# A change to a kernel

A Trainium2 kernel in raw Bass. Each change is traced through the code before it is run; then its result is given, and at the end why.

## The inputs

From the reference program:

~~~python
kernel_name = 'mk_dlrm_tower_d1_rec_r8_2b36f3'
~~~

The reference program's inputs, by name, type and shape:

~~~text
dense_ctx: float32 [2048, 16]
ids: int32 [2048, 16]
tbl_0: float32 [1250, 256]
tbl_1: float32 [12500, 256]
tbl_2: float32 [1000, 256]
tbl_3: float32 [12500, 256]
tbl_4: float32 [1250, 256]
tbl_5: float32 [1250, 256]
tbl_6: float32 [12500, 256]
tbl_7: float32 [12500, 256]
tbl_8: float32 [1000, 256]
tbl_9: float32 [12500, 256]
tbl_10: float32 [1250, 256]
tbl_11: float32 [12500, 256]
tbl_12: float32 [1250, 256]
tbl_13: float32 [12500, 256]
tbl_14: float32 [1000, 256]
tbl_15: float32 [1000, 256]
W_top1: float32 [64, 512]
b_top1: float32 [512]
W_top2: float32 [512, 256]
b_top2: float32 [256]
W_top3: float32 [256, 1]
L0_rec_Ws: float32 [3, 16, 256]
L0_rec_bs: float32 [3, 16]
~~~

## The kernel

This version passes the check below. Parts that the changes do not touch are left out, as marked.

~~~python
from contextlib import ExitStack
import numpy as np
# ... lines 3 to 9 stand in the diff
ACT = mybir.ActivationFunctionType
AX = mybir.AxisListType
VOCABS = [1250, 12500, 1000, 12500, 1250, 1250, 12500, 12500, 1000, 12500, 1250, 12500, 1250, 12500, 1000, 1000]
P = 128
BATCH = 2048
F = 16
E = 256
EC = E // P
ROWS = P // F
TILES = BATCH // ROWS
PAIR = 2
STEPS = TILES // PAIR
GROUPS = BATCH // P
PER = STEPS // GROUPS
TILES_G = PAIR * PER
BLOCKS = PAIR * EC * ROWS
WRAP = F + F // 2
SHIFTS = F // 2
PAIRS = SHIFTS * F + F // 2
SUM_COLS = PAIR * PAIRS
J = 4
R = P // J
G4 = F // 4
DENSE = 16
HID1, HID2 = 512, 256
H1, H2 = HID1 // P, HID2 // P
EMB_RING = 8
EMB_T_RING = 16
PRODS_RING = 3
# ... lines 39 to 46 stand in the diff
FOLD = (14, 19)
REDUCE = (16, 20)
RELU_ADD = 19
# ... lines 50 to 53 left out
LAST, PREV = GROUPS - 1, GROUPS - 2
ROUND_AT = {PER * g + ROUNDS[k] + q: (k, g, q) for g in range(GROUPS) for k in range(2) for q in range(TURNS)
            if PER * g + ROUNDS[k] + q < STEPS}
END_ROUNDS = [(0, LAST, 0), (1, PREV, 0), (0, LAST, 1), (1, PREV, 1), (1, LAST, 0), (1, LAST, 1)]
ROUND_NO = {of: n for n, of in enumerate([ROUND_AT[s] for s in sorted(ROUND_AT)] + END_ROUNDS)}
SIDE_ORDER = sorted([(PER * g + at, what, g) for g in range(GROUPS) for what, at in
# ... lines 60 to 65 stand in the diff
    return g if rest == 0 and 0 <= g < GROUPS else None
# ... lines 67 to 73 stand in the diff
        def sb(name, shape, dt=FP32):
            return ctx.enter_context(nc.sbuf_tensor(name, shape, dt))
        def ps(name, shape):
            return ctx.enter_context(nc.psum_tensor(name, shape, FP32))
        def sem(name):
            return ctx.enter_context(nc.semaphore(name))
        emb = sb("emb", [P, EMB_RING, PAIR * E])
        emb_t = sb("emb_t", [P, EMB_T_RING, BLOCKS * WRAP])
        prods = sb("prods", [P, PRODS_RING, BLOCKS * PAIRS])
        relu0 = sb("relu0", [P, 2, PAIR, PAIRS - F])
# ... lines 84 to 93 stand in the diff
        w_sb = sb("w_sb", [P, EC, 2, 2 * F])
# ... lines 95 to 110 stand in the diff
        sample_sb = sb("sample_sb", [P, R])
        fold_sb = sb("fold_sb", [P, R])
        h0 = sb("h0", [P, 2, P])
        w1_sb = sb("w1_sb", [2 * CAT, HID1])
        w2_sb = sb("w2_sb", [P, H1, HID2])
        w3_sb = sb("w3_sb", [P, H2])
        b_cols = sb("b_cols", [P, H1 + H2])
        h1 = sb("h1", [P, 2, HID1])
        h2 = sb("h2", [P, 2, HID2])
        y_sb = sb("y_sb", [P, GROUPS])
        turn_ps = ps("turn_ps", [P, 2, PAIR * E])
        sum_ps = ps("sum_ps", [P, 2, 512])
        outer_ps = ps("outer_ps", [P, J, 512])
        SIDE = slice(SUM_COLS + F, SUM_COLS + F + P)
# ... lines 125 to 138 stand in the diff
        emb_t_first = sem("emb_t_first")
        prods_first = sem("prods_first")
        turned = sem("turned")
# ... lines 142 to 150 left out
        z0_taken = sem("z0_taken")
        proj_done = sem("proj_done")
        proj_ready = sem("proj_ready")
        z_wide_ready = [sem(f"z_wide_ready{k}") for k in range(2)]
# ... lines 155 to 160 stand in the diff
        h1_done = sem("h1_done")
        h1_ready = sem("h1_ready")
        h2_done = sem("h2_done")
# ... lines 164 to 168 left out
        zeros_out = sem("zeros_out")
        z_out = sem("z_out")
        z_wide_in = sem("z_wide_in")
# ... lines 172 to 178 stand in the diff
            if earlier:
                kind, n = earlier[-1]
                done, count = {"z0": (z0_taken, n + 1), "z_t": (h0_ready, n + 1), "h2a": (h2_ready, H2 * n + 1),
                               "h2b": (h2_ready, H2 * n + 2), "y": (y_ready, n + 1)}[kind]
                eng.wait_ge(done, count)
        def turned_rows(k):
            if k in (2, 3):
                return outer_ps[:, k - 2, :]
            return turn_ps[:, k % 2, :]
# ... lines 188 to 193 left out
        def multiply(eng, k, b0, b1, own, done):
# ... lines 195 to 197 left out
            every = own.rearrange("p n (u f) -> p n u f", u=1).broadcast_to([P, b1 - b0, SHIFTS - 1, F])
            out = prod_blocks(k)[:, b0:b1, F:SHIFTS * F].rearrange("p n (s f) -> p n s f", f=F)
            eng.tensor_tensor(out, every, shifted, ALU.mult).then_inc(done, 1)
        block = ctx.enter_context(nc.Block())
# ... lines 202 to 219 stand in the diff
            sp.dma_start(b_cols[:, 0:H1], b_cols1).then_inc(top_in, 16)
            sp.dma_start(b_cols[:, H1:], b_cols2).then_inc(top_in, 16)
            sp.wait_ge(zeros_ready, 1)
            for n in range(2):
                sp.dma_start(z_spread_dram[n], z_wide[:, 0, :, :].rearrange("p q n -> p (q n)")).then_inc(zeros_out, 16)
            for g in range(LAST):
                z = z_spread_dram[g % 2]
                sp.wait_ge(zeros_out, 2 * 16)
# ... lines 228 to 234 stand in the diff
                sp.dma_start(z_wide[:, 0, :, :].rearrange("p q n -> p (q n)"), z).then_inc(z_wide_in, 16)
            sp.wait_ge(y_ready, GROUPS - 1)
            sp.dma_start(y_out, y_sb[:]).then_inc(y_stored, 16)
# ... lines 238 to 244 stand in the diff
                if k < STEPS:
                    if t == 0:
                        at_least(pool, turned, k - EMB_RING + 1)
                    rows = rows_sb[:, PAIR * k + t:PAIR * k + t + 1].bitcast(UINT32)
                    nc.gpsimd.indirect_dma_start(
                        out=emb[:, k % EMB_RING, t * E:(t + 1) * E], out_offset=None, in_=tables,
                        in_offset=bass.IndirectOffsetOnAxis(ap=rows, axis=0)).then_inc(
                            gathered_first if (k, t) == (0, 0) else gathered[k % EMB_RING], 16)
            def half_shift(k):
                if k < STEPS:
# ... lines 255 to 259 left out
                    nc.gpsimd.tensor_tensor(prod_blocks(k)[:, :, SHIFTS * F:], x[:, :, 0:SHIFTS], x[:, :, SHIFTS:F],
                                            ALU.mult).then_inc(prods_other[k % PRODS_RING], 1)
# ... lines 262 to 265 left out
            def z0_spread(g):
                pool.wait_ge(z0_ready, g + 1)
                at_least(pool, z0_done, g)
                z = z0_rows[:, g % 2, :].rearrange("p (q j u) -> p j q u", j=J, u=1).broadcast_to([P, J, G4, ROWS])
                m = row_sb[:].rearrange("p (a b r) -> p a b r", a=1, b=1).broadcast_to([P, J, G4, ROWS])
                nc.gpsimd.tensor_tensor(z0_diag[:].rearrange("p (j q r) -> p j q r", j=J, q=G4), z, m,
                                        ALU.mult).then_inc(diag_ready, 1)
            def z_spread(g):
# ... lines 274 to 280 stand in the diff
                                        ALU.mult).then_inc(z_wide_ready[1], 1)
            for k in range(LEAD):
# ... lines 283 to 285 left out
            pool.wait_ge(later_in, N_LATER * 16)
            for slot in range(-1, STEPS):
# ... lines 288 to 291 left out
                if (g := group_at(slot, Z0_DIAG)) is not None:
                    z0_spread(g)
                if (g := group_at(slot, Z_BUILD)) is not None:
                    z_spread(g)
            z_spread(PREV)
        @block.vector
        def _(dve):
            dve.wait_ge(ids_in, 16)
            most, offset = (ids_sb[:, TILES + n:TILES + n + 1].bitcast(FP32) for n in range(2))
            nc.vector.tensor_scalar(rows_sb[:, 0:FIRST_ROWS], ids_sb[:, 0:FIRST_ROWS], 0.0, most, ALU.max, ALU.min).then_inc(setup, 1)
            nc.vector.tensor_scalar(rows_sb[:, FIRST_ROWS:], ids_sb[:, FIRST_ROWS:TILES], 0.0, most, ALU.max, ALU.min).then_inc(setup, 1)
            dve.wait_ge(setup, 1)
# ... lines 304 to 330 stand in the diff
                    first = 0
                    if k == 0:
                        first = BLOCKS // PAIR
                        dve.wait_ge(emb_t_first, 2)
                        multiply(nc.vector, k, 0, first, first_tile().rearrange("p (n f) -> p n f", f=F), prods_first)
                    dve.wait_ge(emb_t_ready, 2 * (k + 1))
                    at_least(dve, sums_done, k - PRODS_RING + 1)
                    multiply(nc.vector, k, first, vector_blocks(k), own[:, first:vector_blocks(k), :], prods_dve)
            def finish0(g):
                dve.wait_ge(relu0_ready, 3 * PER * (g + 1))
                at_least(dve, diag_ready, g - 1)
                nc.vector.tensor_reduce(z0_rows[:, g % 2, :], own0[:, g % 2, :, :], AX.X, ALU.add).then_inc(z0_ready, 1)
            def turn_proj(g):
                dve.wait_ge(proj_done, g + 1)
                if g >= PT_RING:
                    dve.wait_ge(outer_done, ROUND_NO[1, g - PT_RING, TURNS - 1] + 1)
                nc.vector.transpose(proj_b[:, g % PT_RING, :].rearrange("p (f m) -> p f m", f=F),
                                    outer_ps[:, PROJ_BANK, :].rearrange("p (s f) -> p f s", f=F)).then_inc(proj_ready, 1)
            def relu_add(g):
                n = ROUND_NO[1, g, 1]
# ... lines 351 to 364 stand in the diff
                z = z0_rows[:, LAST % 2, :].rearrange("p (q j u) -> p j q u", j=J, u=1).broadcast_to([P, J, G4, ROWS])
                m = row_sb[:].rearrange("p (a b r) -> p a b r", a=1, b=1).broadcast_to([P, J, G4, ROWS])
                nc.vector.tensor_tensor(z0_diag[:].rearrange("p (j q r) -> p j q r", j=J, q=G4), z, m,
                                        ALU.mult).then_inc(diag_ready, 1)
            def z_spread_last(k, z):
                m = sample_sb[:].rearrange("p (q r a) -> p q r a", q=1, a=1)
                nc.vector.tensor_tensor(z_wide[:, k, :, :].rearrange("p q (r a) -> p q r a", a=4),
                                        z.rearrange("p (q u a) -> p q u a", q=G4, u=1).broadcast_to([P, G4, R, 4]),
                                        m.broadcast_to([P, G4, R, 4]), ALU.mult).then_inc(z_wide_ready[k], 1)
# ... lines 374 to 393 stand in the diff
                    finish0(g)
                if (g := group_at(slot, TURN_P)) is not None:
# ... lines 396 to 420 stand in the diff
            nc.vector.tensor_copy(h0[:, LAST % 2, :], sum_ps[:, 0, 0:P]).then_inc(h0_ready, 1)
            relu_hidden1_odd(LAST, sum_ps[:, 1, :])
        @block.scalar
        def _(act):
# ... lines 425 to 431 stand in the diff
                    old = k - EMB_T_RING
                    at_least(act, sums_done, old + 1)
                    at_least(act, proj_done, old // PER + 1)
                    src = turned_rows(k).rearrange("p (n f) -> p n f", f=F)
                    out = emb_blocks(k)
                    half = BLOCKS // PAIR if k == 0 else 0
                    nc.scalar.copy(out[:, half:, 0:F], src[:, half:, :]).then_inc(emb_t_ready, 1)
                    nc.scalar.copy(out[:, half:, F:WRAP], src[:, half:, 0:F // 2]).then_inc(emb_t_ready, 1)
            def take_first_tile():
                act.wait_ge(turned_first, 1)
                src = first_tile().rearrange("p (n f) -> p n f", f=F)
                out = emb_blocks(0)[:, 0:BLOCKS // PAIR, :]
                nc.scalar.copy(out[:, :, 0:F], src).then_inc(emb_t_first, 1)
                nc.scalar.copy(out[:, :, F:WRAP], src[:, :, 0:F // 2]).then_inc(emb_t_first, 1)
# ... lines 446 to 452 left out
            def relu_pairs(k):
                if k < STEPS:
                    g, i = divmod(k, PER)
                    act.wait_ge(sums_done, k + 1)
                    if i == 0:
                        at_least(act, z0_ready, g - 1)
                    for t in range(PAIR):
                        nc.scalar.activation(relu0[:, k % 2, t, :], sum_ps[:, k % 2, t * PAIRS + F:(t + 1) * PAIRS], ACT.Relu,
                                             bias=bias_twice[:, 0:1], scale=2.0,
                                             accum_out=own0[:, g % 2, PAIR * i + t, F:F + 1]).then_inc(relu0_ready, 1)
                    own = sum_ps[:, k % 2, 0:SUM_COLS].rearrange("p (t k) -> p t k", k=PAIRS)[:, :, 0:F]
                    nc.scalar.activation(own0[:, g % 2, PAIR * i:PAIR * (i + 1), 0:F], own, ACT.Relu,
                                         bias=bias_sb[:, 0:1]).then_inc(relu0_ready, 1)
# ... lines 466 to 473 stand in the diff
                nc.scalar.activation(h2[:, g % 2, i * P:(i + 1) * P], src, ACT.Relu,
                                     bias=b_cols[:, H1 + i:H1 + i + 1]).then_inc(h2_ready, 1)
# ... lines 476 to 486 stand in the diff
                    act.wait_ge(y_done, g + 1)
                    nc.scalar.copy(y_sb[:, g:g + 1], sum_ps[:, slot % 2, SUM_COLS + F:SUM_COLS + F + 1]).then_inc(y_ready, 1)
            def relu_hidden1(g):
                act.wait_ge(h1_done, g + 1)
                at_least(act, h2_done, H2 * (g - 1))
                for i in range(H1):
                    src = outer_ps[:, H1_BANK + i % 2, i // 2 * P:(i // 2 + 1) * P]
                    nc.scalar.activation(h1[:, g % 2, i * P:(i + 1) * P], src, ACT.Relu,
                                         bias=b_cols[:, i:i + 1]).then_inc(h1_ready, 1)
            def relu_hidden1_even(g, bank):
                act.wait_ge(h1_done, g + 1)
                act.wait_ge(h2_done, H2 * (g - 1))
                for i in (0, 2):
                    nc.scalar.activation(h1[:, g % 2, i * P:(i + 1) * P], bank[:, i // 2 * P:(i // 2 + 1) * P], ACT.Relu,
                                         bias=b_cols[:, i:i + 1]).then_inc(h1_ready, 1)
# ... lines 502 to 508 stand in the diff
                squares(k)
            for slot in range(STEPS):
                if slot == HIDDEN1 - 2:
                    act.wait_ge(top_in, N_TOP * 16)
                if slot - 1 in ROUND_AT and (ROUND_AT[slot - 1][0], ROUND_AT[slot - 1][2]) != (1, 1):
                    relu_round(*ROUND_AT[slot - 1])
                if (g := group_at(slot - 1, HIDDEN1)) is not None:
# ... lines 516 to 523 left out
                    take_side(slot, *SIDE_AT[slot])
                if slot != 1:
# ... lines 526 to 532 stand in the diff
            relu_half(0, LAST, 1, outer_ps[:, 0:2, :])
            relu_half(1, PREV, 1, turn_ps[:])
            relu_half(1, LAST, 0, outer_ps[:, 0:2, :])
            relu_half(1, LAST, 1, turn_ps[:])
            act.wait_ge(y_done, LAST - 1)
            nc.scalar.copy(y_sb[:, LAST - 2:LAST - 1], outer_ps[:, 2, 0:1]).then_inc(y_ready, 1)
            act.wait_ge(z_t_done, LAST)
            nc.scalar.copy(h0[:, PREV % 2, :], outer_ps[:, 1, 0:P]).then_inc(h0_ready, 1)
            relu_hidden1_even(PREV, outer_ps[:, 2, :])
            relu_hidden1_even(LAST, turn_ps[:, 1, :])
            relu_hidden2(PREV, 0, turn_ps[:, 0, 0:P])
            relu_hidden2(PREV, 1, outer_ps[:, 1, 0:P])
            relu_hidden2(LAST, 0, outer_ps[:, 0, 0:P])
            relu_hidden2(LAST, 1, outer_ps[:, 2, 0:P])
            act.wait_ge(y_done, GROUPS)
            nc.scalar.copy(y_sb[:, PREV:], sum_ps[:, 0, 0:2]).then_inc(y_ready, 1)
        @block.tensor
        def _(pe):
# ... lines 551 to 556 left out
            def turn(k):
                if k < STEPS:
# ... lines 559 to 565 left out
                    for i in range(PAIR * EC):
                        if (k, i) == (0, EC):
                            last.then_inc(turned_first, 1)
# ... lines 569 to 574 left out
                        last = nc.tensor.transpose(out[:, i * P:(i + 1) * P], emb[:, k % EMB_RING, i * P:(i + 1) * P],
                                                   ident_sb[:])
                    last.then_inc(turned, 1)
            def sum_pairs(k):
                if k < STEPS:
# ... lines 580 to 583 left out
                    pe.wait_ge(prods_other[k % PRODS_RING], N_OTHER * (k // PRODS_RING + 1))
                    x = prods[:, k % PRODS_RING, :].rearrange("p (t c r k) -> p c r t k", t=PAIR, c=EC, r=ROWS)
# ... lines 586 to 591 stand in the diff
                                    pe.wait_ge(outer_relu, ROUND_NO[1, g - 1, TURNS - 1] + 1)
                                last = nc.tensor.matmul(sum_ps[s * 2 * F:(s + 1) * 2 * F, k % 2, 0:SUM_COLS], w_sb[:, c, odd, :],
                                                        x[:, c, 2 * s + odd, :, :], start=c == 0 and odd == 0,
                                                        stop=c == EC - 1 and odd == 1)
                    last.then_inc(sums_done, 1)
# ... lines 597 to 603 stand in the diff
                    last = nc.tensor.matmul(out, w2_sb[:, a, i * P:(i + 1) * P], h1[:, g % 2, a * P:(a + 1) * P],
                                            start=a == 0, stop=a == H1 - 1)
                last.then_inc(h2_done, 1)
            def output(g, out):
                pe.wait_ge(h2_ready, H2 * (g + 1))
                for i in range(H2):
                    last = nc.tensor.matmul(out, h2[:, g % 2, i * P:(i + 1) * P], w3_sb[:, i:i + 1], start=i == 0, stop=i == H2 - 1)
                last.then_inc(y_done, 1)
            def side(slot, what, g):
# ... lines 613 to 615 left out
                if what == "z0":
                    pe.wait_ge(diag_ready, g + 1)
                    nc.tensor.matmul(sum_ps[:, slot % 2, SUM_COLS:SUM_COLS + F], z0_diag[:], own_sb[:],
                                     start=True, stop=True).then_inc(z0_done, 1)
                elif what == "z_t":
                    turn_features(g, sum_ps[:, slot % 2, SIDE])
                elif what in ("h2a", "h2b"):
                    pe.wait_ge(h1_ready, H1 * (g + 1))
                    hidden2(g, 0 if what == "h2a" else 1, sum_ps[:, slot % 2, SIDE])
                else:
                    output(g, sum_ps[:, slot % 2, SUM_COLS + F:SUM_COLS + F + 1])
# ... lines 627 to 660 stand in the diff
                                                                         a=2, t=PAIR, c=EC, r=ROWS)
                for c in range(EC):
                    for j in range(J):
                        last = nc.tensor.matmul(outer_ps[j * R:(j + 1) * R, PROJ_BANK, :], wp_sb[:, c, :],
                                                x[:, j // 2, j % 2, c, :, :, 0:F], start=c == 0, stop=c == EC - 1)
# ... lines 666 to 686 stand in the diff
                pe.wait_ge(end_relu_dve, n)
            def hidden1(g, banks):
                pe.wait_ge(h0_ready, g + 1)
                for i in range(H1):
                    rows = slice(i % 2 * CAT, (i % 2 + 1) * CAT)
                    last = nc.tensor.matmul(banks[i % 2][:, i // 2 * P:(i // 2 + 1) * P], w1_sb[rows, i * P:(i + 1) * P],
                                            h0[rows, g % 2, :], start=True, stop=True)
                last.then_inc(h1_done, 1)
# ... lines 695 to 697 left out
            pe.wait_ge(consts_in, N_CONSTS * 16)
            h1_banks = (outer_ps[:, H1_BANK, :], outer_ps[:, H1_BANK + 1, :])
# ... lines 700 to 707 stand in the diff
                    turn(3)
                    pe.wait_ge(prods_first, 1)
# ... lines 710 to 715 left out
                if slot == STEPS - 1:
                    pe.wait_ge(outer_relu, ROUND_NO[0, PREV, 1] + 1)
# ... lines 718 to 720 left out
                if (g := group_at(slot, PROJ)) is not None:
                    project(g)
                for k in range(2):
                    if (g := group_at(slot, FOLD[k])) is not None and (k, g) != (0, PREV):
                        fold(k, g)
                if slot in ROUND_AT:
                    outer_round(*ROUND_AT[slot])
                if (g := group_at(slot, HIDDEN1)) is not None and slot < STEPS - 1:
# ... lines 729 to 736 stand in the diff
            pe.wait_ge(relu0_ready, 3 * STEPS)
            pe.wait_ge(y_ready, LAST - 2)
            pe.wait_ge(diag_ready, GROUPS)
            nc.tensor.matmul(sum_ps[:, 1, SUM_COLS:SUM_COLS + F], z0_diag[:], own_sb[:], start=True, stop=True).then_inc(z0_done, 1)
            hidden2(LAST - 2, 1, turn_ps[:, 0, 0:P])
            pe.wait_ge(proj_ready, GROUPS)
            pe.wait_ge(z_ready[0], LAST)
            pe.wait_ge(z_wide_ready[0], 1)
            end_round(0, LAST, 0, outer)
            pe.wait_ge(z_wide_ready[1], LAST)
            pe.wait_ge(h2_ready, H2 * (LAST - 1))
            pe.wait_ge(z0_taken, GROUPS)
            end_round(1, PREV, 0, other)
            wait_end_relus(0, LAST, 0)
            end_round(0, LAST, 1, outer)
# ... lines 752 to 762 stand in the diff
            end_round(1, LAST, 1, other)
# ... lines 764 to 772 stand in the diff
            pe.wait_ge(h1_ready, H1 * (LAST - 1) + 2)
            pe.wait_ge(h1_ready_dve, 2)
            hidden2(PREV, 0, turn_ps[:, 0, 0:P])
            hidden1(LAST, (turn_ps[:, 1, :], sum_ps[:, 1, :]))
            hidden2(PREV, 1, outer_ps[:, 1, 0:P])
            pe.wait_ge(h1_ready, H1 * (LAST - 1) + 4)
# ... lines 779 to 781 left out
            output(PREV, sum_ps[:, 0, 0:1])
            output(LAST, sum_ps[:, 0, 1:2])
def shape_constants():
    row_of = np.arange(P) // F
    field_of = np.arange(P) % F
    in_32 = np.arange(P) % R
# ... lines 788 to 798 stand in the diff
    x = {name: np.asarray(a) for name, a in inputs.items()}
    ids = x["ids"].reshape(GROUPS, J, G4, ROWS, F).transpose(3, 4, 0, 2, 1).reshape(P, TILES)
    w = x["L0_rec_Ws"].reshape(3, F, EC, P).transpose(3, 0, 2, 1)
    w_cols = np.zeros((P, EC, 2, 2 * F), w.dtype)
# ... lines 803 to 818 stand in the diff
    arrays = {name: np.ascontiguousarray(a) for name, a in arrays.items()}
    nc = bacc.Bacc("TRN2", target_bir_lowering=False, num_devices=1)
    args = [nc.dram_tensor(name, a.shape, mybir.dt.from_np(a.dtype), kind="ExternalInput").ap() for name, a in arrays.items()]
    y = nc.dram_tensor("y", (P, GROUPS), FP32, kind="ExternalOutput").ap()
    build(nc, *args, y)
    r = run_bass_kernel_spmd(nc, [arrays], core_ids=[0])
    return np.ascontiguousarray(r.results[0]["y"].T).reshape(BATCH, 1)
~~~

## The check

Each version is built for the chip and then run in the instruction-level simulator with its race detector on. The run must end, and the outputs must be finite and agree with the reference within bounds. A version can fail by a data race, a semaphore race, a deadlock, NaN or inf, wrong values, a read of memory that it has not written, or a refusal by the build. The simulator fills memory that was never written with NaN and refuses most reads of bytes that still belong to an earlier tile. The race detector takes semaphore waits and drains, with what follows from them, as order. Queue order serves between TensorE's matmuls and transposes, except in the row-tile case below; on another engine it does not order a compute instruction's write after an earlier compute instruction's read, whatever the distance. It also counts as data races, when nothing orders them, two engines on one PSUM bank and 32-partition quadrant, reads included; two matmuls from different row tiles of one tiling mode into one bank and quadrant; and two Pool instructions in which different Q7 cores both read or both write the same 16 partitions, the cores being counted from each operand's start partition. A wait on an engine's compute instruction covers its earlier compute instructions. Most reads of SBUF or PSUM bytes last written under another tensor's name are refused, padding included.

## Change 1, to the kernel above

~~~diff
--- before.py
+++ after.py
@@ -3,7 +3,6 @@
 import concourse.bass as bass
 from concourse import mybir
 FP32 = mybir.dt.float32
-BF16 = mybir.dt.bfloat16
 INT32 = mybir.dt.int32
 UINT32 = mybir.dt.uint32
 ALU = mybir.AluOpType
@@ -39,8 +38,8 @@
 PT_RING = 2
 LEAD = 3
 FIRST_ROWS = 4 * PAIR
-HALF_G = 2
-TURNS = G4 // HALF_G
+TURNS = 2
+HALF_F = F // TURNS
 PROJ, Z0_FIN, TURN_P, Z0_DIAG, Z0_SUM = 11, 9, 12, 9, 10
 Z_BUILD = 16
 ROUNDS = (12, 16)
@@ -60,6 +59,7 @@
                      (("z0", Z0_SUM), ("z_t", Z_T), ("h2a", HIDDEN2[0]), ("h2b", HIDDEN2[1]), ("y", OUTPUT))])
 SIDE_AT = {s: (what, g) for s, what, g in SIDE_ORDER}
 CAT = 3 * F + DENSE
+Z_AT = (DENSE, DENSE + F, DENSE + 2 * F)
 PROJ_BANK, FOLD_BANK, H1_BANK = 0, (0, 1), 2
 def group_at(slot, offset):
     g, rest = divmod(slot - offset, PER)
@@ -67,7 +67,7 @@
 def at_least(eng, sem, value):
     if value > 0:
         eng.wait_ge(sem, value)
-def build(nc, tables, ids_t, ident, w_cols, biases, bias_rows, bias_parts, w_proj, own_field, row_mask,
+def build(nc, tables, ids_t, ident, w_cols, biases, bias_fo, bias_cat, w_proj, own_field, row_mask,
           sample_mask, fold_sel, dense_b, w_top1, b_cols1, w_top2, b_cols2, w_top3, y_out):
     ctx = ExitStack()
     with ctx:
@@ -84,10 +84,11 @@
         own0 = sb("own0", [P, 2, TILES_G, F + 1])
         z0_rows = sb("z0_rows", [P, 2, TILES_G])
         z0_diag = sb("z0_diag", [P, P])
-        z_cat = sb("z_cat", [P, GROUPS, CAT])
+        z_cat = sb("z_cat", [P, GROUPS, CAT + R - F])
+        z_sum = sb("z_sum", [P, 2, R])
         z_wide = sb("z_wide", [P, 2, G4, R * 4])
         proj_b = sb("proj_b", [P, PT_RING, F * 2 * F])
-        relu_k = sb("relu_k", [P, 2, TURNS, J, HALF_G, F * F])
+        relu_k = sb("relu_k", [P, 2, TURNS, J, F * R])
         ids_sb = sb("ids_sb", [P, TILES + 2], INT32)
         rows_sb = sb("rows_sb", [P, TILES], INT32)
         ident_sb = sb("ident_sb", [P, P])
@@ -95,16 +96,10 @@
         wp_sb = sb("wp_sb", [P, EC, 2 * F])
         bias_sb = sb("bias_sb", [P, 1])
         bias_twice = sb("bias_twice", [P, 1])
-        bias_in = sb("bias_in", [P, 2 * F])
-        parts_sb = sb("parts_sb", [P, 3])
-        bias_hi = sb("bias_hi", [P, 2 * F], BF16)
-        bias_mid = sb("bias_mid", [P, 2 * F], BF16)
-        bias_lo = sb("bias_lo", [P, 2 * F], BF16)
-        rest_hi = sb("rest_hi", [P, 2 * F])
-        rest_mid = sb("rest_mid", [P, 2 * F])
-        bias_part = sb("bias_part", [P, 2, 2 * F])
-        bias_wide = sb("bias_wide", [P, 2, F * F], BF16)
-        ones_sb = sb("ones_sb", [P, P], BF16)
+        bias_k = sb("bias_k", [P, 2])
+        bias_less = sb("bias_less", [P, 1])
+        bias_feat = sb("bias_feat", [P, 1])
+        bias_all = sb("bias_all", [P, 1])
         own_sb = sb("own_sb", [P, F])
         row_sb = sb("row_sb", [P, ROWS])
         z_spread_dram = [nc.dram_tensor(f"z_spread{n}", (P, F * R), FP32, kind="Internal").ap() for n in range(2)]
@@ -125,14 +120,13 @@
         ids_in = sem("ids_in")
         ident_in = sem("ident_in")
         consts_in = sem("consts_in")
-        bias_in_done = sem("bias_in_done")
         later_in = sem("later_in")
         top_in = sem("top_in")
         setup = sem("setup")
         rows_first = sem("rows_first")
         rows_ready = sem("rows_ready")
-        ones_ready = sem("ones_ready")
-        bias_ready = sem("bias_ready")
+        bias_less_ready = sem("bias_less_ready")
+        bias_all_ready = sem("bias_all_ready")
         gathered = [sem(f"gathered{j}") for j in range(EMB_RING)]
         gathered_first = sem("gathered_first")
         turned_first = sem("turned_first")
@@ -155,6 +149,7 @@
         outer_done = sem("outer_done")
         outer_relu = sem("outer_relu")
         fold_done = [sem(f"fold_done{k}") for k in range(2)]
+        z_summed = [sem(f"z_summed{k}") for k in range(2)]
         z_ready = [sem(f"z_ready{k}") for k in range(2)]
         z_t_done = sem("z_t_done")
         h0_ready = sem("h0_ready")
@@ -172,7 +167,7 @@
         end_relu_act = sem("end_relu_act")
         end_relu_dve = sem("end_relu_dve")
         h1_ready_dve = sem("h1_ready_dve")
-        N_CONSTS, N_BIAS, N_LATER, N_TOP = 2, 2, 5, 6
+        N_CONSTS, N_LATER, N_TOP = 4, 5, 6
         N_OTHER = 3
         def wait_side(eng, slot):
             earlier = [(kind, n) for at, kind, n in SIDE_ORDER if at <= slot and (slot - at) % 2 == 0]
@@ -202,18 +197,18 @@
         @block.sync
         def _(sp):
             sp.dma_start(ids_sb[:], ids_t).then_inc(ids_in, 16)
-            sp.dma_start(bias_in[:], bias_rows).then_inc(bias_in_done, 16)
-            sp.dma_start(parts_sb[:], bias_parts).then_inc(bias_in_done, 16)
             sp.dma_start(ident_sb[:], ident).then_inc(ident_in, 16)
             sp.dma_start(w_sb[:], w_cols).then_inc(consts_in, 16)
             sp.dma_start(bias_sb[:], biases).then_inc(consts_in, 16)
+            sp.dma_start(bias_k[:], bias_fo).then_inc(consts_in, 16)
+            sp.dma_start(bias_feat[:], bias_cat).then_inc(consts_in, 16)
             sp.dma_start(wp_sb[:], w_proj).then_inc(later_in, 16)
             sp.dma_start(own_sb[:], own_field).then_inc(later_in, 16)
             sp.dma_start(row_sb[:], row_mask).then_inc(later_in, 16)
             sp.dma_start(sample_sb[:], sample_mask).then_inc(later_in, 16)
             sp.dma_start(fold_sb[:], fold_sel).then_inc(later_in, 16)
             sp.wait_ge(gathered[2], PAIR * 16)
-            sp.dma_start(z_cat[:, :, 3 * F:], dense_b).then_inc(top_in, 16)
+            sp.dma_start(z_cat[:, :, 0:DENSE], dense_b).then_inc(top_in, 16)
             sp.dma_start(w1_sb[:], w_top1).then_inc(top_in, 16)
             sp.dma_start(w2_sb[:], w_top2).then_inc(top_in, 16)
             sp.dma_start(w3_sb[:], w_top3).then_inc(top_in, 16)
@@ -228,7 +223,7 @@
                 sp.wait_ge(z0_taken, g + 1)
                 for j in range(J):
                     diagonal = bass.AP(z.tensor, z.offset + j * R * F * R, [[F * R + 4, R], [R * 4, G4], [1, 4]])
-                    sp.dma_start(diagonal, z_cat[j * R:(j + 1) * R, g, 0:F].rearrange("p (q a) -> p q a", q=G4)).then_inc(z_out, 16)
+                    sp.dma_start(diagonal, z_cat[j * R:(j + 1) * R, g, Z_AT[0]:Z_AT[0] + F].rearrange("p (q a) -> p q a", q=G4)).then_inc(z_out, 16)
                 sp.wait_ge(z_out, J * 16 * (g + 1))
                 if g > 0:
                     sp.wait_ge(outer_done, ROUND_NO[0, g - 1, TURNS - 1] + 1)
@@ -238,7 +233,6 @@
             sp.wait_ge(y_stored, 16)
         @block.gpsimd
         def _(pool):
-            nc.gpsimd.memset(ones_sb[:], 1.0).then_inc(ones_ready, 1)
             nc.gpsimd.memset(z_wide[:, 0, :, :].rearrange("p q n -> p (q n)"), 0.0).then_inc(zeros_ready, 1)
             pool.wait_ge(rows_first, 1)
             def gather(k, t):
@@ -274,7 +268,7 @@
                 pool.wait_ge(z_ready[0], g + 1)
                 if g > 0:
                     pool.wait_ge(outer_done, ROUND_NO[1, g - 1, TURNS - 1] + 1)
-                z = z_cat[:, g, F:2 * F].rearrange("p (q u a) -> p q u a", q=G4, u=1)
+                z = z_cat[:, g, Z_AT[1]:Z_AT[1] + F].rearrange("p (q u a) -> p q u a", q=G4, u=1)
                 m = sample_sb[:].rearrange("p (q r a) -> p q r a", q=1, a=1)
                 nc.gpsimd.tensor_tensor(z_wide[:, 1, :, :].rearrange("p q (r a) -> p q r a", a=4),
                                         z.broadcast_to([P, G4, R, 4]), m.broadcast_to([P, G4, R, 4]),
@@ -304,27 +298,6 @@
             nc.vector.tensor_scalar(rows_sb[:, 0:FIRST_ROWS], rows_sb[:, 0:FIRST_ROWS], offset, None, ALU.add).then_inc(rows_first, 1)
             dve.wait_ge(setup, 2)
             nc.vector.tensor_scalar(rows_sb[:, FIRST_ROWS:], rows_sb[:, FIRST_ROWS:], offset, None, ALU.add).then_inc(rows_ready, 1)
-            dve.wait_ge(bias_in_done, N_BIAS * 16)
-            nc.vector.tensor_copy(bias_hi[:], bias_in[:]).then_inc(setup, 1)
-            dve.wait_ge(setup, 3)
-            nc.vector.tensor_tensor(rest_hi[:], bias_in[:], bias_hi[:], ALU.subtract).then_inc(setup, 1)
-            dve.wait_ge(setup, 4)
-            nc.vector.tensor_copy(bias_mid[:], rest_hi[:]).then_inc(setup, 1)
-            dve.wait_ge(setup, 5)
-            nc.vector.tensor_tensor(rest_mid[:], rest_hi[:], bias_mid[:], ALU.subtract).then_inc(setup, 1)
-            dve.wait_ge(setup, 6)
-            nc.vector.tensor_copy(bias_lo[:], rest_mid[:]).then_inc(setup, 1)
-            dve.wait_ge(setup, 7)
-            nc.vector.tensor_scalar(bias_part[:, 0, :], bias_hi[:], parts_sb[:, 0:1], None, ALU.mult).then_inc(setup, 1)
-            dve.wait_ge(setup, 8)
-            nc.vector.scalar_tensor_tensor(out=bias_part[:, 1, :], in0=bias_mid[:], scalar=parts_sb[:, 1:2],
-                                           in1=bias_part[:, 0, :], op0=ALU.mult, op1=ALU.add).then_inc(setup, 1)
-            dve.wait_ge(setup, 9)
-            nc.vector.scalar_tensor_tensor(out=rest_mid[:], in0=bias_lo[:], scalar=parts_sb[:, 2:3],
-                                           in1=bias_part[:, 1, :], op0=ALU.mult, op1=ALU.add).then_inc(setup, 1)
-            dve.wait_ge(setup, 10)
-            b = rest_mid[:].rearrange("p (k u o) -> p k u o", k=2, u=1).broadcast_to([P, 2, F, F])
-            nc.vector.tensor_copy(bias_wide[:].rearrange("p k (f o) -> p k f o", o=F), b).then_inc(bias_ready, 1)
             def products(k):
                 if k < STEPS:
                     own = turned_rows(k).rearrange("p (n f) -> p n f", f=F)
@@ -351,14 +324,16 @@
                 dve.wait_ge(outer_done, n + 1)
                 dve.wait_ge(outer_relu, n)
                 at_least(dve, fold_done[1], g)
-                first, second = (relu_k[:, 1, q, :, :, :].rearrange("p j h n -> p (j h n)") for q in range(TURNS))
-                nc.vector.scalar_tensor_tensor(out=second, in0=outer_ps[:].rearrange("p j n -> p (j n)"), scalar=0.0,
+                first, second = (relu_k[:, 1, q, :, :].rearrange("p j n -> p (j n)") for q in range(TURNS))
+                nc.vector.scalar_tensor_tensor(out=second, in0=outer_ps[:].rearrange("p j n -> p (j n)"), scalar=bias_less[:],
                                                in1=first, op0=ALU.max, op1=ALU.add).then_inc(outer_relu, 1)
-            def reduce_fields(k, g):
+            def reduce_fields(k, g, src):
                 dve.wait_ge(fold_done[k], g + 1)
-                nc.vector.tensor_reduce(z_cat[:, g, (k + 1) * F:(k + 2) * F],
-                                        outer_ps[:, FOLD_BANK[k], 0:P].rearrange("p (f o) -> p o f", o=F),
-                                        AX.X, ALU.add).then_inc(z_ready[k], 1)
+                nc.vector.tensor_reduce(z_sum[:, k, :], src.rearrange("p (r a) -> p r a", r=R), AX.X, ALU.add).then_inc(z_summed[k], 1)
+                dve.wait_ge(z_summed[k], g + 1)
+                if k == 1:
+                    dve.wait_ge(z_ready[0], g + 1)
+                nc.vector.transpose(z_cat[:, g, Z_AT[k + 1]:Z_AT[k + 1] + R], z_sum[:, k, :]).then_inc(z_ready[k], 1)
             def z0_spread_last():
                 dve.wait_ge(z0_ready, GROUPS)
                 dve.wait_ge(z0_done, LAST)
@@ -374,20 +349,17 @@
             def relu_half(k, g, q, src):
                 dve.wait_ge(outer_done, ROUND_NO[k, g, q] + 1)
                 dve.wait_ge(fold_done[k], g)
-                nc.vector.tensor_scalar(relu_k[:, k, q, 2:, :, :].rearrange("p j h n -> p j (h n)"), src, 0.0, None,
-                                        ALU.max).then_inc(end_relu_dve, 1)
+                nc.vector.tensor_scalar(relu_k[:, k, q, 2:, :], src, bias_k[:, k:k + 1], 0.0, ALU.add, ALU.max).then_inc(end_relu_dve, 1)
             def relu_hidden1_odd(g, bank):
                 dve.wait_ge(h1_done, g + 1)
                 dve.wait_ge(h2_done, H2 * (g - 1))
                 for i in (1, 3):
                     nc.vector.tensor_scalar(h1[:, g % 2, i * P:(i + 1) * P], bank[:, i // 2 * P:(i // 2 + 1) * P], b_cols[:, i:i + 1], 0.0,
                                             ALU.add, ALU.max).then_inc(h1_ready_dve, 1)
-            def reduce_last(k, g, src):
-                dve.wait_ge(fold_done[k], g + 1)
-                nc.vector.tensor_reduce(z_cat[:, g, (k + 1) * F:(k + 2) * F], src.rearrange("p (f o) -> p o f", o=F),
-                                        AX.X, ALU.add).then_inc(z_ready[k], 1)
             for slot in range(STEPS):
                 products(slot)
+                if slot == RELU_ADD - 1:
+                    dve.wait_ge(bias_less_ready, 1)
                 if (g := group_at(slot, RELU_ADD)) is not None:
                     relu_add(g)
                 if (g := group_at(slot, Z0_FIN)) is not None:
@@ -396,25 +368,25 @@
                     turn_proj(g)
                 for k in range(2):
                     if (g := group_at(slot, REDUCE[k])) is not None:
-                        reduce_fields(k, g)
+                        reduce_fields(k, g, outer_ps[:, FOLD_BANK[k], 0:P])
             turn_proj(LAST)
             finish0(LAST)
             z0_spread_last()
-            reduce_last(0, PREV, outer_ps[:, 1, 0:F * F])
+            reduce_fields(0, PREV, outer_ps[:, 1, 0:P])
             dve.wait_ge(z0_done, GROUPS)
             z_spread_last(0, sum_ps[:, 1, SUM_COLS:SUM_COLS + F])
             relu_half(0, LAST, 0, outer_ps[:, 2:, :])
             relu_half(1, PREV, 0, sum_ps[:])
             relu_half(0, LAST, 1, outer_ps[:, 2:, :])
             relu_half(1, PREV, 1, sum_ps[:])
-            reduce_last(0, LAST, outer_ps[:, 0, 0:F * F])
+            reduce_fields(0, LAST, outer_ps[:, 0, 0:P])
             dve.wait_ge(z_ready[0], GROUPS)
             dve.wait_ge(outer_done, ROUND_NO[1, PREV, 1] + 1)
-            z_spread_last(1, z_cat[:, LAST, F:2 * F])
-            reduce_last(1, PREV, turn_ps[:, 0, 0:F * F])
+            z_spread_last(1, z_cat[:, LAST, Z_AT[1]:Z_AT[1] + F])
+            reduce_fields(1, PREV, turn_ps[:, 0, 0:P])
             relu_half(1, LAST, 0, outer_ps[:, 2:, :])
             relu_half(1, LAST, 1, sum_ps[:])
-            reduce_last(1, LAST, outer_ps[:, 0, 0:F * F])
+            reduce_fields(1, LAST, outer_ps[:, 0, 0:P])
             relu_hidden1_odd(PREV, outer_ps[:, 3, :])
             dve.wait_ge(z_t_done, GROUPS)
             dve.wait_ge(h1_done, LAST - 1)
@@ -425,7 +397,10 @@
             act.wait_ge(consts_in, N_CONSTS * 16)
             nc.scalar.activation(h1[:, 0, 0:1], bias_sb[:], ACT.Relu)
             nc.scalar.mul(bias_twice[:], bias_sb[:], 2.0).then_inc(bias_twice_ready, 1)
+            nc.scalar.mul(bias_less[:], bias_k[:, 1:2], -1.0).then_inc(bias_less_ready, 1)
+            nc.scalar.mul(bias_all[:], bias_feat[:], float(HALF_F * F)).then_inc(bias_all_ready, 1)
             act.wait_ge(bias_twice_ready, 1)
+            act.wait_ge(bias_all_ready, 1)
             def take_turned(k):
                 if k < STEPS:
                     act.wait_ge(turned, k + 1)
@@ -466,8 +441,8 @@
             def relu_round(k, g, q):
                 act.wait_ge(outer_done, ROUND_NO[k, g, q] + 1)
                 at_least(act, fold_done[k], g)
-                nc.scalar.activation(relu_k[:, k, q, :, :, :].rearrange("p j h n -> p (j h n)"),
-                                     outer_ps[:].rearrange("p j n -> p (j n)"), ACT.Relu).then_inc(outer_relu, 1)
+                nc.scalar.activation(relu_k[:, k, q, :, :].rearrange("p j n -> p (j n)"), outer_ps[:].rearrange("p j n -> p (j n)"),
+                                     ACT.Relu, bias=bias_k[:, k:k + 1]).then_inc(outer_relu, 1)
             def relu_hidden2(g, i, src):
                 act.wait_ge(h2_done, H2 * g + i + 1)
                 at_least(act, y_done, g - 1)
@@ -476,11 +451,11 @@
             def take_side(slot, what, g):
                 if what == "z0":
                     act.wait_ge(z0_done, g + 1)
-                    nc.scalar.copy(z_cat[:, g, 0:F], sum_ps[:, slot % 2, SUM_COLS:SUM_COLS + F]).then_inc(z0_taken, 1)
+                    nc.scalar.copy(z_cat[:, g, Z_AT[0]:Z_AT[0] + F], sum_ps[:, slot % 2, SUM_COLS:SUM_COLS + F]).then_inc(z0_taken, 1)
                 elif what == "z_t":
                     act.wait_ge(z_t_done, g + 1)
                     at_least(act, h1_done, g - 1)
-                    nc.scalar.copy(h0[:, g % 2, :], sum_ps[:, slot % 2, SIDE]).then_inc(h0_ready, 1)
+                    nc.scalar.activation(h0[:, g % 2, :], sum_ps[:, slot % 2, SIDE], ACT.Identity, bias=bias_all[:, 0:1]).then_inc(h0_ready, 1)
                 elif what in ("h2a", "h2b"):
                     relu_hidden2(g, 0 if what == "h2a" else 1, sum_ps[:, slot % 2, SIDE])
                 else:
@@ -502,7 +477,7 @@
             def relu_half(k, g, q, src):
                 act.wait_ge(outer_done, ROUND_NO[k, g, q] + 1)
                 act.wait_ge(fold_done[k], g)
-                nc.scalar.activation(relu_k[:, k, q, 0:2, :, :].rearrange("p j h n -> p j (h n)"), src, ACT.Relu).then_inc(end_relu_act, 1)
+                nc.scalar.activation(relu_k[:, k, q, 0:2, :], src, ACT.Relu, bias=bias_k[:, k:k + 1]).then_inc(end_relu_act, 1)
             take_first_tile()
             for k in range(3):
                 take_turned(k)
@@ -526,7 +501,7 @@
                     squares(ahead)
             relu_hidden2(LAST - 2, 0, sum_ps[:, 0, SIDE])
             act.wait_ge(z_wide_ready[0], 1)
-            nc.scalar.copy(z_cat[:, LAST, 0:F], sum_ps[:, 1, SUM_COLS:SUM_COLS + F]).then_inc(z0_taken, 1)
+            nc.scalar.copy(z_cat[:, LAST, Z_AT[0]:Z_AT[0] + F], sum_ps[:, 1, SUM_COLS:SUM_COLS + F]).then_inc(z0_taken, 1)
             relu_hidden2(LAST - 2, 1, turn_ps[:, 0, 0:P])
             relu_half(0, LAST, 0, outer_ps[:, 0:2, :])
             relu_half(1, PREV, 0, turn_ps[:])
@@ -586,6 +561,8 @@
                     for c in range(EC):
                         for odd in range(2):
                             for s in range(ROWS // 2):
+                                if (c, odd, s) == (1, 1, 1) and (g := group_at(k, ROUNDS[0])) is not None:
+                                    pe.wait_ge(z_wide_in, 16 * (g + 1))
                                 if (c, odd, s) == (1, 1, 2) and k > 0:
                                     wait_gathered(k + 3)
                                 if (c, odd, s) == (1, 1, 3) and (g := group_at(k, PROJ)) is not None and g > 0:
@@ -597,7 +574,7 @@
             def turn_features(g, out):
                 pe.wait_ge(z_ready[1], g + 1)
                 for half in range(2):
-                    last = nc.tensor.matmul(out[half * CAT:(half + 1) * CAT, :], z_cat[:, g, :], ident_sb[:], start=True, stop=True)
+                    last = nc.tensor.matmul(out[half * CAT:(half + 1) * CAT, :], z_cat[:, g, 0:CAT], ident_sb[:], start=True, stop=True)
                 last.then_inc(z_t_done, 1)
             def hidden2(g, i, out):
                 for a in range(H1):
@@ -627,34 +604,25 @@
             def outer_round(k, g, q):
                 if q > 0:
                     pe.wait_ge(outer_relu, ROUND_NO[k, g, q])
-                b = bias_wide[:, k, :].rearrange("p (h n) -> p h n", h=1).broadcast_to([P, HALF_G, F * F])
-                for j in range(J):
-                    if q == 0 and j == 0:
-                        pe.wait_ge(proj_ready if k == 0 else z_ready[0], g + 1)
+                for j in ((2, 3, 0, 1), (0, 1, 2, 3))[k]:
+                    if q == 0 and j == 2 and k == 0:
+                        pe.wait_ge(proj_ready, g + 1)
+                    if q == 0 and j == 0 and k == 1:
+                        pe.wait_ge(z_wide_ready[1], g + 1)
+                    if q == 0 and j == 2 and k == 1:
+                        at_least(pe, h1_ready, H1 * g)
                     if q == 0 and j == 1 and k == 0:
                         at_least(pe, z_ready[1], g)
-                    if q == 0 and j == 2 and k == 1:
-                        at_least(pe, h1_ready, H1 * g)
-                    if q == 0 and j == 3 and k == 0:
-                        pe.wait_ge(z_wide_in, 16 * (g + 1))
-                    if q == 0 and j == 3 and k == 1:
-                        pe.wait_ge(z_wide_ready[1], g + 1)
-                    nc.tensor.matmul(outer_ps[:, j, :], ones_sb[j * R:(j + 1) * R, :], b[j * R:(j + 1) * R, :, :],
-                                     start=True, stop=False)
-                products_of_round(k, g, q, [outer_ps[:, j, :] for j in range(J)])
+                    last = outer_product(k, g, q, j, outer_ps[:, j, :])
+                last.then_inc(outer_done, 1)
             def end_round(k, g, q, banks):
-                b = bias_wide[:, k, :].rearrange("p (h n) -> p h n", h=1).broadcast_to([P, HALF_G, F * F])
                 for j in range(J):
-                    nc.tensor.matmul(banks[j], ones_sb[j * R:(j + 1) * R, :], b[j * R:(j + 1) * R, :, :], start=True, stop=False)
-                products_of_round(k, g, q, banks)
-            def products_of_round(k, g, q, banks):
-                y = proj_b[:, g % PT_RING, :].rearrange("p (f k o) -> p k f o", f=F, k=2)
-                for h in range(HALF_G):
-                    for j in range(J):
-                        last = nc.tensor.matmul(banks[j][:, h * F * F:(h + 1) * F * F],
-                                                z_wide[j * R:(j + 1) * R, k, q * HALF_G + h, :],
-                                                y[j * R:(j + 1) * R, k, :, :], start=False, stop=h == HALF_G - 1)
+                    last = outer_product(k, g, q, j, banks[j])
                 last.then_inc(outer_done, 1)
+            def outer_product(k, g, q, j, out):
+                y = proj_b[j * R:(j + 1) * R, g % PT_RING, :].rearrange("p (n k) -> p k n", k=2)
+                return nc.tensor.matmul(out, y[:, k, q * HALF_F * F:(q + 1) * HALF_F * F],
+                                        z_wide[j * R:(j + 1) * R, k, :, :].rearrange("p q n -> p (q n)"), start=True, stop=True)
             def project(g):
                 pe.wait_ge(emb_t_ready, 2 * PER * (g + 1))
                 x = emb_t[:, g % 2 * PER:(g % 2 + 1) * PER, :].rearrange("p (q a) (t c r w) -> p a t c q r w",
@@ -666,21 +634,19 @@
                 last.then_inc(proj_done, 1)
             def fold(k, g):
                 pe.wait_ge(outer_relu, ROUND_NO[k, g, TURNS - 1] + 1)
-                first = k * HALF_G
-                for q in range(first, G4):
-                    for half in range(2):
-                        for j in range(J):
-                            last = nc.tensor.matmul(outer_ps[j * R:(j + 1) * R, FOLD_BANK[k], 0:P], fold_sb[:],
-                                                    relu_k[:, k, q // HALF_G, j, q % HALF_G, half * P:(half + 1) * P],
-                                                    start=(q, half) == (first, 0), stop=(q, half) == (G4 - 1, 1))
+                for q in range(k, TURNS):
+                    last = add_round(k, q, outer_ps[:, FOLD_BANK[k], 0:P], q == k, q == TURNS - 1)
                 last.then_inc(fold_done[k], 1)
             def end_fold(k, g, q, out):
-                for h in range(HALF_G):
-                    for j in range(J):
-                        last = nc.tensor.matmul(out[j * R:(j + 1) * R, :], fold_sb[:], relu_k[:, k, q, j, h, :],
-                                                start=q == 0 and h == 0, stop=q == TURNS - 1 and h == HALF_G - 1)
+                last = add_round(k, q, out, q == 0, q == TURNS - 1)
                 if q == TURNS - 1:
                     last.then_inc(fold_done[k], 1)
+            def add_round(k, q, out, first, final):
+                for n in range(G4):
+                    for j in range(J):
+                        last = nc.tensor.matmul(out[j * R:(j + 1) * R, :], fold_sb[:], relu_k[:, k, q, j, n * P:(n + 1) * P],
+                                                start=first and n == 0, stop=final and n == G4 - 1)
+                return last
             def wait_end_relus(k, g, q):
                 n = END_ROUNDS.index((k, g, q)) + 1
                 pe.wait_ge(end_relu_act, n)
@@ -700,8 +666,6 @@
             for slot in range(STEPS):
                 if slot == PROJ:
                     pe.wait_ge(later_in, N_LATER * 16)
-                    pe.wait_ge(ones_ready, 1)
-                    pe.wait_ge(bias_ready, 1)
                 if slot == HIDDEN1 - 2:
                     pe.wait_ge(top_in, N_TOP * 16)
                 if slot == 0:
@@ -729,8 +693,8 @@
                     hidden1(g, h1_banks)
             outer = [outer_ps[:, j, :] for j in range(J)]
             other = [turn_ps[:, 0, :], turn_ps[:, 1, :], sum_ps[:, 0, :], sum_ps[:, 1, :]]
-            end_fold(0, PREV, 0, outer_ps[:, 1, 0:F * F])
-            end_fold(0, PREV, 1, outer_ps[:, 1, 0:F * F])
+            end_fold(0, PREV, 0, outer_ps[:, 1, 0:P])
+            end_fold(0, PREV, 1, outer_ps[:, 1, 0:P])
             pe.wait_ge(h1_ready, H1 * (LAST - 1))
             pe.wait_ge(relu0_ready, 3 * (STEPS - 1))
             hidden2(LAST - 2, 0, sum_ps[:, 0, SIDE])
@@ -752,11 +716,11 @@
             wait_end_relus(1, PREV, 0)
             end_round(1, PREV, 1, other)
             wait_end_relus(0, LAST, 1)
-            end_fold(0, LAST, 0, outer_ps[:, 0, 0:F * F])
-            end_fold(0, LAST, 1, outer_ps[:, 0, 0:F * F])
+            end_fold(0, LAST, 0, outer_ps[:, 0, 0:P])
+            end_fold(0, LAST, 1, outer_ps[:, 0, 0:P])
             wait_end_relus(1, PREV, 1)
-            end_fold(1, PREV, 0, turn_ps[:, 0, 0:F * F])
-            end_fold(1, PREV, 1, turn_ps[:, 0, 0:F * F])
+            end_fold(1, PREV, 0, turn_ps[:, 0, 0:P])
+            end_fold(1, PREV, 1, turn_ps[:, 0, 0:P])
             pe.wait_ge(z_wide_ready[1], GROUPS)
             end_round(1, LAST, 0, outer)
             pe.wait_ge(z_ready[1], LAST)
@@ -764,9 +728,9 @@
             wait_end_relus(1, LAST, 0)
             output(LAST - 2, outer_ps[:, 2, 0:1])
             turn_features(PREV, outer_ps[:, 1, 0:P])
-            end_fold(1, LAST, 0, outer_ps[:, 0, 0:F * F])
+            end_fold(1, LAST, 0, outer_ps[:, 0, 0:P])
             wait_end_relus(1, LAST, 1)
-            end_fold(1, LAST, 1, outer_ps[:, 0, 0:F * F])
+            end_fold(1, LAST, 1, outer_ps[:, 0, 0:P])
             pe.wait_ge(y_ready, LAST - 1)
             hidden1(PREV, (outer_ps[:, 2, :], outer_ps[:, 3, :]))
             turn_features(LAST, sum_ps[:, 0, 0:P])
@@ -788,11 +752,10 @@
     return dict(
         id_limits=np.tile(np.stack([np.array(VOCABS) - 1, np.cumsum([0] + VOCABS[:-1])], axis=1).astype(np.float32), (ROWS, 1)),
         ident=np.eye(P, dtype=np.float32),
-        bias_parts=(in_32[:, None] == np.arange(3)[None, :]).astype(np.float32),
         own_field=(field_of[:, None] == np.arange(F)[None, :]).astype(np.float32),
         row_mask=(row_of[:, None] == np.arange(ROWS)[None, :]).astype(np.float32),
         sample_mask=(in_32[:, None] == np.arange(R)[None, :]).astype(np.float32),
-        fold_sel=(np.arange(P)[:, None] // 4 == np.arange(R)[None, :]).astype(np.float32))
+        fold_sel=(field_of[:, None] == np.arange(R)[None, :] % F).astype(np.float32))
 def kernel(**inputs):
     import concourse.bacc as bacc
     from concourse.bass_utils import run_bass_kernel_spmd
@@ -803,16 +766,19 @@
     w_cols[:, :, 0, :F] = w[:, 0]
     w_cols[:, :, 1, F:] = w[:, 0]
     b = x["L0_rec_bs"]
+    b_cat = np.zeros((P, 1), b.dtype)
+    b_cat[Z_AT[2]:CAT, 0] = b_cat[CAT + Z_AT[2]:, 0] = b[2]
+    w_top1 = np.concatenate([x["W_top1"][3 * F:], x["W_top1"][:3 * F]], axis=0)
     const = shape_constants()
     arrays = {
         "tables": np.concatenate([x[f"tbl_{i}"] for i in range(F)], axis=0),
         "ids_t": np.concatenate([ids, const["id_limits"].view(np.int32)], axis=1), "ident": const["ident"],
         "w_cols": w_cols, "biases": np.tile(b[0].reshape(F, 1), (ROWS, 1)),
-        "bias_rows": np.tile(b[1:3].reshape(1, 2 * F), (P, 1)), "bias_parts": const["bias_parts"],
-        "w_proj": w[:, 1:3].transpose(0, 2, 1, 3).reshape(P, EC, 2 * F),
+        "bias_fo": np.tile(b[1:3].T, (P // F, 1)), "bias_cat": b_cat,
+        "w_proj": w[:, 1:3].transpose(0, 2, 3, 1).reshape(P, EC, 2 * F),
         "own_field": const["own_field"], "row_mask": const["row_mask"], "sample_mask": const["sample_mask"],
         "fold_sel": const["fold_sel"], "dense_b": x["dense_ctx"].reshape(GROUPS, P, DENSE).transpose(1, 0, 2),
-        "w_top1": np.concatenate([x["W_top1"], x["W_top1"]], axis=0), "b_cols1": x["b_top1"].reshape(H1, P).T,
+        "w_top1": np.concatenate([w_top1, w_top1], axis=0), "b_cols1": x["b_top1"].reshape(H1, P).T,
         "w_top2": x["W_top2"].reshape(H1, P, HID2).transpose(1, 0, 2), "b_cols2": x["b_top2"].reshape(H2, P).T,
         "w_top3": x["W_top3"].reshape(H2, P).T,
     }
~~~

### Trace

1. Hunks in order.
- BF16 goes. HALF_G becomes HALF_F = 8, and TURNS stays 2. Z_AT = (16, 32, 48).
- z_cat becomes [P,16,80]. z_sum [P,2,32] is new. relu_k becomes [P,2,2,4,512].
- The bf16 bias tensors and ones_sb go. bias_k, bias_less, bias_feat and bias_all arrive.
- Semaphores: bias_in_done, ones_ready and bias_ready go. bias_less_ready, bias_all_ready and z_summed[2] arrive. N_CONSTS is 4.
- SP: two new constant loads. Dense goes to z_cat columns 0:16.
- DVE: bias setup removed, relu_add clamps at -b, and reduce_fields gains a transpose.
- ACT: bias enters the relus, and bias_all enters h0.
- PE: the z_wide_in wait moves to sum_pairs. Outer operands swap, with one matmul per bank. fold goes through add_round.
- Host: fold_sel, w_proj, W_top1 order, b_cat.

2. Projection layout. w[:,1:3] is (P,2,EC,F), and transpose(0,2,3,1) makes the columns (o,k), so m = 2o+k. turn_proj puts block f at columns 32f+m, with samples on partitions. `"p (n k) -> p k n"` then gives n = 16f+o. The slice q*128:(q+1)*128 takes eight f. The layout agrees.

3. Outer product. The stationary operand is y, 32 partitions × 128 columns at a step of 2. The moving operand is z_wide, 32 × 512. The output is 128 × 512 fp32, exactly one bank. z_wide is diagonal in sample r, so out[(f,o),(q,r,a)] = y[r,f,o]·z[r,4q+a]. bias_k row p is b[1:3] at o = p%16, which is the right bias. Row tile j always goes to banks[j], so no two row tiles share a bank in a round.

4. Fold. fold_sel column m selects p%16 == m%16, so 32 output rows hold the 16 o values twice. add_round sums n = 0..3 and q. start is set at n == 0 per j, and each j is its own quadrant. The Trainium skill's PSUM page has first_mm clear only bank × written quadrants, so the four groups stand apart. The reduce over a leaves [o dup, r], and the 32×32 transpose leaves [sample, o dup]. All 32 rows are written, so no NaN is read.

5. Does the duplicate half damage z_cat? k=0 writes 32:64 and k=1 writes 48:80, inside the 80-wide row. Columns 48:64 must end with k=1, and `dve.wait_ge(z_ready[0], g + 1)` precedes the second transpose. Pool and z_spread_last read 32:48, which k=1 does not touch. z0 has 16:32 and dense 0:16. turn_features reads 0:64, and W_top1 is reordered dense first. The layout is consistent.

6. z_sum has one slot per k. Can the reduce for g+1 overwrite it under transpose g?
- k=0: reduce_fields(1,g) on DVE waits z_ready[0] >= g+1 before reduce(0,g+1) at slot 8g+24. In the tail, reduce(0,LAST) precedes reduce(1,PREV). However, its fold_done[0] follows `pe.wait_ge(z_ready[0], LAST)`, which is transpose(0,PREV).
- k=1: outer_round(0,g+1) waits z_ready[1] >= g+1 at j == 1, before fold(1,g+1). In the tail, `pe.wait_ge(z_ready[1], LAST)` precedes end_fold(1,LAST).
The read after the reduce has the z_summed wait.

7. relu_add algebra. The wanted sum is relu(x1+b)+relu(x2+b). The stored value is relu(x1+b)+max(x2,-b), short by b. Per o, 8·16 = 128 entries are short, and bias_all = 128·b[2] on rows 48:64 and 112:128. relu_add runs at 8g+19 <= 127, so g = 0..13. PREV and LAST use relu_half with the full bias, and their h0 copies add nothing. That matches.

8. Bias readiness. ACT waits consts_in at 64, and exactly four DMAs increment it. It then waits bias_all_ready before later uses. bias_twice_ready is still waited. DVE waits bias_less_ready at slot 18, and relu_add first runs at 19. DVE reads bias_k only in the tail, and ACT's increment followed its consts wait, so the load is ordered. `setup` now ends at 2, its last waited value.

9. Removed PE waits, bank by bank.
- Round (0,g,0), order 2,3,0,1: banks 2 and 3 were last read by relu_add for (1,g-1,1). Bank 0 holds the projection, and proj_ready is waited first. Bank 1 holds fold(1,g-1), and z_ready[1] >= g is waited.
- Round (1,g,0): bank 0 holds fold(0,g), read by the reduce. The old z_ready[0] wait is gone, but z_wide_ready[1] >= g+1 comes from Pool after `pool.wait_ge(z_ready[0], g + 1)`. Bank 1's round was covered by fold(0,g)'s outer_relu wait. Banks 2 and 3 have h1_ready >= 4g before j = 2.
- q = 1 waits for the previous relu.

10. The z_wide_in wait sits in sum_pairs(k) at k = 8g+12. Is that issued before the outer round of that slot? The call line is left out, but sum_pairs' outer_relu wait for group_at(k, PROJ) guards the project of the same slot, so the call comes first. g runs 0..14 for k < 128, matching the 15 SP loads. LAST uses z_wide_ready[0]. Can it hang? The load needs z0_taken >= g+1, from the side matmul of slot 8g+10, and outer_done of group g-1. Both are issued earlier on PE. The ACT take at slot 8g+10 needs nothing from sum_pairs(8g+12) in the printed lines.

11. Tail banks. end_round(1,LAST,0) overwrites outer bank 0, read by reduce(0,LAST). z_wide_ready[1] >= 16 follows DVE's z_ready[0] wait. turn_ps bank 0 is rewritten after z_ready[1] >= 15. end_fold(1,LAST,0) into bank 0 follows wait_end_relus(1,LAST,0). Each is covered.

12. relu_k reuse. ACT waits fold_done[k] >= g, and fold(1,g) waited for relu_add, which read the first half. Space: z_cat grows 1024 bytes and z_sum adds 256, while the removed bias and ones tensors free about 2 KB. Transpose operands are fp32 SBUF in 32×32 blocks. The PSUM reduce has one PSUM input. Both are legal.

13. Weighing. No fault was found in layout, counts or order. The riskiest new access is the single-slot z_sum rewrite in the tail, closed by `pe.wait_ge(z_ready[0], LAST)`. Next is the moved z_wide_in wait, closed by its place in sum_pairs. What remains uncertain lies in lines left out. The forecast is a pass.

Verdict before the run: it passes the check (chance of passing: 86 in 100).

### Result

The version passed the check.

## Why change 1 passed

A near version failed with a data race:

~~~text
PsumBankConflict: PSUM bank conflict (core 0): PE WRITE(outer_ps) and the earlier Activation READ(outer_ps) both use PSUM bank 7, partitions 0-31, and nothing orders them: the earlier instruction is Activation instruction #168 and engine PE is only synchronized with Activation instructions through #160.
Prior Instruction I-2729 : ACT Activation out=[dt.float32@h1_set+384:[[1024, 128], [1, 128]]] in=[dt.float32@outer_ps_set+1664:[[2048, 128], [1, 128]], dt.float32@b_cols_set+3:[[6, 128], [1, 1]], 1, 0] func=ActivationFunctionType.Relu  update:S[h1_ready]++1
[cut]
~~~

From that version to this one:

~~~diff
--- before.py
+++ after.py
@@ -605,8 +605,8 @@
                 if q > 0:
                     pe.wait_ge(outer_relu, ROUND_NO[k, g, q])
-                for j in reversed(range(J)):
-                    if q == 0 and j == 3 and k == 0:
+                for j in ((2, 3, 0, 1), (0, 1, 2, 3))[k]:
+                    if q == 0 and j == 2 and k == 0:
                         pe.wait_ge(proj_ready, g + 1)
-                    if q == 0 and j == 3 and k == 1:
+                    if q == 0 and j == 0 and k == 1:
                         pe.wait_ge(z_wide_ready[1], g + 1)
                     if q == 0 and j == 2 and k == 1:
~~~

The fragile place is the first k = 1 outer round of a group. Its four matmuls overwrite `outer_ps` banks 0 to 3, and ACT's `relu_hidden1` reads banks 2 and 3 through `outer_ps[:, H1_BANK + i % 2, ...]` with `H1_BANK` = 2. Only `at_least(pe, h1_ready, H1 * g)`, issued before j == 2, frees both. The order `(0, 1, 2, 3)` puts that wait ahead of the writes to banks 2 and 3.

The near version ran `reversed(range(J))`, so j = 3 was issued before that wait, with only `z_wide_ready[1]` in front of it. The message fits. The ACT read at `outer_ps_set+1664` is 3·512 + 128, which is bank index 3, and `h1_set+384` is 3·128, so it is hidden unit block i = 3. The instruction was #168 and PE was synchronized only through #160. The message does not print the matmul's j, but bank index 3 makes it likely the j = 3 outer product.

For k = 0 the order 2, 3, 0, 1 is sound: `fold(1, g-1)` has already waited for the `outer_relu` of the last reader of banks 2 and 3, `proj_ready` precedes bank 0, and `z_ready[1]` precedes bank 1.

The rule that two engines on one bank and quadrant need an order comes from the check and the message; the PSUM page of the Trainium skill states the same hazard.

The trace in hindsight. The forecast was right. Step 9 decided it: "Banks 2 and 3 have h1_ready >= 4g before j = 2" is the exact order that the near version lacked. Step 13 ranked the `z_sum` rewrite and the moved `z_wide_in` wait as riskiest instead, though the near run shows that the bank order was a real edge. Step 10 inferred the place of the `sum_pairs` call, which is left out; the pass, with the race detector on, supports that inference and settles its question of a hang in the simulator. The chip was not run.

To carry over. When a loop over PSUM banks is reordered while its waits are tied to particular indices, list for each bank the last reader on another engine and check that its wait is issued before that bank's first write, including banks that rely on a wait placed at another index.
